# A change to a kernel

A Trainium2 kernel in Tile for eight cores. Each change is traced through the code before it is run; then its result is given, and at the end why.

## The inputs

From the reference program:

~~~python
kernel_name = 'mk_conv_attn_hybrid_d2_conv_nhwc96_eedcf0'
~~~

The reference program's inputs, by name, type and shape, before any split over the cores:

~~~text
x: bfloat16 [64, 55, 55, 96]
L0_conv_raw_kernel: bfloat16 [96, 25, 25]
L0_conv_bias: bfloat16 [96]
L1_attn_w1: bfloat16 [192, 96]
L1_attn_bn1_gamma: bfloat16 [192]
L1_attn_bn1_beta: bfloat16 [192]
L1_attn_bn1_mean: bfloat16 [192]
L1_attn_bn1_var: bfloat16 [192]
L1_attn_r: bfloat16 [192, 192]
L1_attn_i: bfloat16 [192, 192]
L1_attn_rb: bfloat16 [192]
L1_attn_ib: bfloat16 [192]
L1_attn_w2: bfloat16 [96, 192]
L1_attn_bn2_gamma: bfloat16 [96]
L1_attn_bn2_beta: bfloat16 [96]
L1_attn_bn2_mean: bfloat16 [96]
L1_attn_bn2_var: bfloat16 [96]
L1_ffn_W1: bfloat16 [384, 96]
L1_ffn_b1: bfloat16 [384]
L1_ffn_W2: bfloat16 [96, 384]
L1_ffn_b2: bfloat16 [96]
~~~

## The kernel

This version passes the check below. Parts that the changes do not touch are left out, as marked.

~~~python
import numpy as np
import ml_dtypes
import concourse.bass as bass
import concourse.tile as tile
from concourse import mybir
F16 = mybir.dt.float16
F32 = mybir.dt.float32
BF = mybir.dt.bfloat16
U16 = mybir.dt.uint16
U8 = mybir.dt.uint8
A = mybir.AluOpType
AF = mybir.ActivationFunctionType
X = mybir.AxisListType.X
S = 55
C = 96
CP = 98
H = 192
NK = 28
NG = 36
NB = 8
YP = 57
TOK = 2 * YP
def input_shard_spec():
    return {"x": (("core_a", "core_b", "hbm"), None, None, None)}
def _consts():
    ind = np.zeros((81, 19, 19, 19), np.float32)
    for dy in range(9):
        for dx in range(9):
            for qo in range(19):
                qi = qo + dy - 4
                if 0 <= qi < 19:
                    ind[dy * 9 + dx, qo, dx + 5, qi] = 1.0
    n = np.arange(S)
    k1 = np.arange(NK)
    isq = 1.0 / np.sqrt(S)
    ph = 2 * np.pi * np.outer(n, k1) / S
    f = np.zeros((TOK, 2, 2, NK))
    yy = n % 3 * 19 + n // 3
    for b in range(2):
        f[b * YP + yy, 0, b] = np.cos(ph) * isq
        f[b * YP + yy, 1, b] = -np.sin(ph) * isq
    k = k1[:, None] + S * n[None, :]
    th = 2 * np.pi * ((n[:, None, None] * k[None]) % (S * S)) / (S * S)
    d = np.zeros((128, NK, 112))
    d[0:S, :, 0:S] = np.cos(th) * isq
    d[64:64 + S, :, 0:S] = np.sin(th) * isq
    d[0:S, :, 56:56 + S] = -np.sin(th) * isq
    d[64:64 + S, :, 56:56 + S] = np.cos(th) * isq
    e = np.zeros((112, NK, 110))
    tk = th.transpose(2, 1, 0)
    e[0:S, :, 0:S] = np.cos(tk) * isq * 0.5
    e[56:56 + S, :, 0:S] = -np.sin(tk) * isq * 0.5
    e[0:S, :, S:] = np.sin(tk) * isq * 0.5
    e[56:56 + S, :, S:] = np.cos(tk) * isq * 0.5
    w = np.where(k1 == 0, 1.0, 2.0)[:, None]
    fi = np.zeros((NK, 2, 2, 2, YP))
    for b in range(2):
        fi[:, b, 0, b, 0:S] = np.cos(ph.T) * w * isq
        fi[:, b, 1, b, 0:S] = -np.sin(ph.T) * w * isq
        fi[0, b, 1, b, 0:S] = 1.0
    sel = np.zeros((5, 19, 2, 3, 5, TOK))
    for b in range(2):
        for py in range(3):
            for r in range(5):
                for q in range(19):
                    sel[r, q, b, py, r, b * YP + 3 * q + py] = 1.0
    im = np.zeros((C, CP))
    im[:, :C] = np.eye(C)
# ... lines 69 to 79 stand in the diff
        "eyeb": np.eye(128).astype(ml_dtypes.bfloat16),
    }
class Ctx:
    pass
# ... lines 84 to 96 stand in the diff
def _rsqrt(nc, out, v, scale=1.0, eps=1e-5):
    nc.vector.tensor_scalar(v, v, scale, eps, A.mult, A.add)
    nc.scalar.activation(v, v, AF.Sqrt)
    nc.vector.reciprocal(out, v)
# ... lines 101 to 107 stand in the diff
    for i, nm in enumerate(("gamma", "var", "beta", "mean")):
        ld(out=pv[:, i, :], in_=ins["L1_attn_bn1_" + nm][:].rearrange("(i p) -> p i", p=96))
    s1 = wp.tile([96, 2], F32, name="s1")
    b1 = wp.tile([96, 2], F32, name="b1")
    nc.vector.tensor_copy(s1[:], pv[:, 1, :])
    _rsqrt(nc, s1[:], s1[:])
    nc.vector.tensor_tensor(s1[:], s1[:], pv[:, 0, :], A.mult)
    nc.vector.tensor_tensor(b1[:], pv[:, 3, :], s1[:], A.mult)
    nc.vector.tensor_tensor(b1[:], pv[:, 2, :], b1[:], A.subtract)
    wf = wp.tile([96, 2, C], F32, name="wf")
    wm = wp.tile([96, 2], F32, name="wm")
    wa = wp.tile([96, 2, CP], F16, name="wa")
    for i in range(2):
        nc.vector.tensor_scalar(wf[:, i, :], wl[:, i, :], s1[:, i:i + 1], None, A.mult)
    nc.vector.tensor_reduce(wm[:], wf[:], X, A.add)
    nc.vector.tensor_scalar(wm[:], wm[:], 1.0 / C, None, A.mult)
    for i in range(2):
        nc.vector.tensor_scalar(wa[:, i, 0:C], wf[:, i, :], wm[:, i:i + 1], None, A.subtract)
    nc.vector.tensor_copy(wa[:, :, C], b1[:])
    nc.vector.memset(wa[:, :, C + 1:CP], 0.0)
    k.w1T = cp.tile([128, H], F16, name="w1T")
    nc.vector.memset(k.w1T[96:128], 0.0)
    ps = k.psum.tile([128, 2, 1024], F16, name="ps", tag="ps")
    for i in range(2):
        nc.tensor.transpose(ps[0:97, 0, i * 96:i * 96 + 96], wa[:, i, 0:97], cs["eye"][0:96, 0:96])
    nc.scalar.copy(k.w1T[0:97], ps[0:97, 0, 0:H])
    w2l = wp.tile([96, H], BF, name="w2l")
    ld(out=w2l[:], in_=ins["L1_attn_w2"][:, :])
    qv = wp.tile([96, 4], BF, name="qv")
    for i, nm in enumerate(("gamma", "var", "beta", "mean")):
        ld(out=qv[:, i:i + 1], in_=ins["L1_attn_bn2_" + nm][:].unsqueeze(1))
    s2 = wp.tile([96, 1], F32, name="s2")
    b2 = wp.tile([96, 1], F32, name="b2")
    nc.vector.tensor_copy(s2[:], qv[:, 1:2])
    _rsqrt(nc, s2[:], s2[:])
    nc.vector.tensor_tensor(s2[:], s2[:], qv[:, 0:1], A.mult)
    nc.vector.tensor_tensor(b2[:], qv[:, 3:4], s2[:], A.mult)
    nc.vector.tensor_tensor(b2[:], qv[:, 2:3], b2[:], A.subtract)
    w2d = wp.tile([96, 384], F16, name="w2d")
    nc.vector.memset(w2d[:], 0.0)
    nc.vector.tensor_scalar(w2d[:, 0:H], w2l[:], s2[:], None, A.mult)
    nc.vector.tensor_copy(w2d[:, 320:384], w2d[:, 128:H])
    b2h = wp.tile([96, 1], F16, name="b2h")
    nc.vector.tensor_copy(b2h[:], b2[:])
    ps2 = k.psum.tile([128, 2, 512], F32, name="ps", tag="ps")
    for i in range(3):
        nc.tensor.matmul(ps2[:, 0, i * CP:(i + 1) * CP], lhsT=w2d[:, i * 128:(i + 1) * 128], rhs=cs["im"][:],
                         start=True, stop=True)
    nc.tensor.matmul(ps2[0:CP, 1, 0:1], lhsT=cs["im"][:], rhs=b2h[:], start=True, stop=True)
    k.w2T = cp.tile([128, 3 * CP], F16, name="w2T")
    flat = ps2[:, 0, 0:3 * CP]
    nc.scalar.activation(k.w2T[:], flat, AF.Copy)
    k.b2c = cp.tile([CP, 1], F32, name="b2c")
    nc.vector.tensor_copy(k.b2c[:], ps2[0:CP, 1, 0:1])
    k.one = cp.tile([CP, S], F16, name="one")
    nc.vector.memset(k.one[:], 1.0)
    k.ones = cp.tile([128, 128], F16, name="ones")
    nc.vector.memset(k.ones[:], 1.0)
    prm = wp.tile([128, 2, 4], BF, name="prm")
    for i, nm in enumerate(("r", "i")):
        t = ins["L1_attn_" + nm]
        ld(out=prm[:, 0, i:i + 1], in_=bass.AP(t, 0, [[H + 1, 128], [1, 1]]))
        for q in range(2):
            ld(out=prm[q * 64:q * 64 + 64, 1, i:i + 1], in_=bass.AP(t, 128 * (H + 1), [[H + 1, 64], [1, 1]]))
    for i, nm in enumerate(("rb", "ib")):
        t = ins["L1_attn_" + nm]
        ld(out=prm[:, 0, 2 + i:3 + i], in_=t[0:128].unsqueeze(1))
        for q in range(2):
            ld(out=prm[q * 64:q * 64 + 64, 1, 2 + i:3 + i], in_=t[128:192].unsqueeze(1))
    k.prm = cp.tile([128, 2, 4], F32, name="prmf")
    nc.vector.tensor_copy(k.prm[:], prm[:])
    fl = wp.tile([128, 3, C + 1], BF, name="fl")
    ld(out=fl[:, :, 0:C], in_=ins["L1_ffn_W1"][:, :].rearrange("(i p) c -> p i c", p=128))
    ld(out=fl[:, :, C:C + 1], in_=ins["L1_ffn_b1"][:].rearrange("(i p o) -> p i o", p=128, o=1))
    fh = wp.tile([128, 3, C + 1], F16, name="fh")
    fq = wp.tile([128, 3, C + 1], F16, name="fq")
    nc.vector.tensor_copy(fh[:], fl[:])
    _quant(nc.vector, fq[:], fh[:])
    gl = wp.tile([96, 384], BF, name="gl")
    ld(out=gl[:], in_=ins["L1_ffn_W2"][:, :])
    gh = wp.tile([96, 384], F16, name="gh")
    gq = wp.tile([96, 384], F16, name="gq")
    nc.vector.tensor_copy(gh[:], gl[:])
    _quant(nc.vector, gq[:], gh[:])
    ps3 = k.psum.tile([128, 2, 1024], F16, name="ps", tag="ps")
    for i in range(3):
        nc.tensor.transpose(ps3[0:97, 0, i * 128:(i + 1) * 128], fq[:, i, :], cs["eye"][:])
        nc.tensor.transpose(ps3[:, 1, i * C:(i + 1) * C], gq[:, i * 128:(i + 1) * 128], cs["eye"][0:96, 0:96])
    k.f1T = cp.tile([128, 384], F16, name="f1T")
    nc.vector.memset(k.f1T[96:128], 0.0)
    k.f2T = cp.tile([128, 3, C], F16, name="f2T")
    nc.scalar.copy(k.f1T[0:97], ps3[0:97, 0, 0:384])
    nc.scalar.copy(k.f2T[:], ps3[:, 1, 0:3 * C].rearrange("p (a b) -> p a b", a=3))
    hl = wp.tile([1, C], BF, name="hl")
    ld(out=hl[:], in_=ins["L1_ffn_b2"][:].unsqueeze(0))
    hh = wp.tile([1, C], F16, name="hh")
    k.fb2 = cp.tile([128, 4, C], F16, name="fb2")
    nc.vector.memset(k.fb2[:], 0.0)
    nc.vector.tensor_copy(hh[:], hl[:])
    for i in range(4):
        _quant(nc.vector, k.fb2[0:1, i, :], hh[:])
def _evac(k, out, in_, n, relu=False):
    nc = k.nc
    ca, cv = 0.84 * n + 60, 1.05 * n + 70
    if k.la + ca <= k.lv + cv:
        k.la += ca
        if relu:
            nc.scalar.activation(out, in_, AF.Relu)
        else:
            nc.scalar.copy(out, in_)
    else:
        k.lv += cv
        if relu:
            nc.vector.tensor_scalar(out, in_, 0.0, None, A.max)
        else:
# ... lines 223 to 396 stand in the diff
        sd = k.sp.tile([128, 3, 14, 2, 56], F16, name="sd", bufs=1)
        for i in range(3):
            ab = k.sp.tile([128, 14, 112], F16, name="ab")
            for q0 in (0, 8):
                n = 8 if q0 == 0 else 6
                ps = k.psum.tile([128, 2, 512], F32, name="ps", tag="ps")
                hn2 = n // 2
                for q in range(n):
                    k1 = half * 14 + q0 + q
# ... lines 406 to 415 stand in the diff
                yield
            pc = 0 if i < 2 else 1
            rd, idg, rb, ib = (k.prm[:, pc, j:j + 1] for j in range(4))
            a_, b_ = ab[:, :, 0:56], ab[:, :, 56:112]
            W = 14 * 56
            tsef = k.sp.tile([128, 5, 14, 56], F16, name="tsef")
            nc.vector.tensor_scalar(tsef[:, 0], a_, rd, rb, A.mult, A.add)
            nc.scalar.activation(tsef[:, 1], b_, AF.Abs, scale=idg)
            nc.vector.tensor_scalar(tsef[:, 2], a_, idg, ib, A.mult, A.add)
            nc.vector.tensor_scalar(tsef[:, 3], b_, rd, None, A.mult)
            t, s, e, f, p = (tsef[:, j].rearrange("p a b -> p (a b)") for j in range(5))
            k.la += 840
            k.lv += 4000
            yield
            nc.vector.tensor_tensor(p, e, f, A.add)
            nc.vector.tensor_tensor(f, e, f, A.subtract)
            nc.vector.tensor_tensor(s, t, s, A.max)
            nc.vector.tensor_tensor(s, t, s, A.add)
            nc.vector.tensor_scalar(tsef[:, 3:5].rearrange("p a b c -> p (a b c)"),
                                    tsef[:, 3:5].rearrange("p a b c -> p (a b c)"), 0.0, None, A.max)
            nc.vector.tensor_scalar(sd[:, i, :, 0, :], tsef[:, 1], 0.0, None, A.max)
            nc.vector.tensor_tensor(sd[:, i, :, 1, :], tsef[:, 4], tsef[:, 3], A.subtract)
            yield
        for q0 in range(half * 14, half * 14 + 14, 4):
            nq = min(4, half * 14 + 14 - q0)
            ps = k.psum.tile([128, 2, 512], F32, name="ps", tag="ps")
            for q in range(nq):
                kk = q0 + q - half * 14
                o = ps[0:112, q // 2, q % 2 * 2 * CP:(q % 2 + 1) * 2 * CP]
                nc.tensor.matmul(o, lhsT=sd[:, 2, kk].rearrange("p s w -> p (s w)"), rhs=k.w2T[:, CP:3 * CP],
                                 start=True, stop=False)
                for b in range(2):
                    nc.tensor.matmul(o[:, b * CP:(b + 1) * CP], lhsT=sd[:, b, kk].rearrange("p s w -> p (s w)"),
                                     rhs=k.w2T[:, 0:CP], start=False, stop=(b == 1))
            if nq == 4:
                _evac(k, Yp[:, 2 * q0:2 * q0 + 8, :].rearrange("p (a n) c -> p a (n c)", a=2), ps[0:112, :, 0:4 * CP], 8 * CP)
# ... lines 452 to 476 stand in the diff
            nc.vector.tensor_copy(Ct[:, x0 + a:x0 + a + m, :].rearrange("p x c -> p (x c)"), ps[0:112, a // 10, 0:m * CP])
            k.lv += 0.53 * m * CP + 70
        yield
NCH = 7
class Chunk:
    pass
def _tail_stages(k, emit):
    nc, cs, tp = k.nc, k.cs, k.tp
    def load(ch):
        ch.tl = k.tl[ch.g % len(k.tl)]
        for b in range(2):
            nc.sync.dma_start(out=ch.tl[b * YP:b * YP + S, 0:ch.n, :], in_=k.tD[2 * ch.pr + b, :, ch.x0:ch.x0 + ch.n, :])
    def inv(ch):
        n, x0 = ch.n, ch.x0
        ps = k.psum.tile([128, 2, 512], F32, name="pt", tag="pt")
        ch.t2 = t2 = tp.tile([TOK, 8, CP], F16, name="t2", bufs=10)
        for a in range(0, n, 4):
            m = min(4, n - a)
            o = ps[0:TOK, a // 4, 0:m * CP]
            nc.tensor.matmul(o, lhsT=cs["fi"][:], rhs=k.Ct[ch.pr][:, x0 + a:x0 + a + m, :].rearrange("p x c -> p (x c)"),
                             start=True, stop=False)
            ov = o.rearrange("p (x c) -> p x c", c=CP)
            nc.tensor.matmul(ov[:, :, C], lhsT=cs["eye"][0:TOK, 0:TOK], rhs=k.mt[:, ch.pr, x0 + a:x0 + a + m],
                             start=False, stop=False)
            nc.tensor.matmul(ov[:, :, 0:C], lhsT=cs["eye"][0:TOK, 0:TOK], rhs=ch.tl[:, a:a + m, :],
                             start=False, stop=True)
        if n == 8:
            _evac(k, t2[:].rearrange("p (a x) c -> p a (x c)", a=2), ps[0:TOK, :, 0:4 * CP], 8 * CP)
        else:
            for a in range(0, n, 4):
                m = min(4, n - a)
                _evac(k, t2[:, a:a + m, :].rearrange("p x c -> p (x c)"), ps[0:TOK, a // 4, 0:m * CP], m * CP)
    def cen(ch):
        n = ch.n
        ch.xc = tp.tile([TOK, 8, C], F16, name="xc", bufs=3)
        nc.gpsimd.tensor_tensor(ch.xc[:, 0:n], ch.t2[:, 0:n, 0:C], ch.t2[:, 0:n, C:C + 1].broadcast_to([TOK, n, C]), A.subtract)
        ch.sq = tp.tile([TOK, 8, C], BF, name="sq2")
        nc.gpsimd.tensor_tensor(ch.sq[:, 0:n], ch.xc[:, 0:n], ch.xc[:, 0:n], A.mult)
    def var(ch):
        n = ch.n
        ch.v = tp.tile([TOK, 8], F32, name="v", bufs=3)
        nc.vector.tensor_reduce(ch.v[:, 0:n], ch.sq[:, 0:n], X, A.add)
        nc.vector.tensor_scalar(ch.v[:, 0:n], ch.v[:, 0:n], 1.0 / C, 1e-5, A.mult, A.add)
        nc.scalar.activation(ch.v[:, 0:n], ch.v[:, 0:n], AF.Sqrt)
        k.lv += 1100
        k.la += 60
    def nrm(ch):
        n = ch.n
        nc.vector.reciprocal(ch.v[:, 0:n], ch.v[:, 0:n])
        ch.xn = tp.tile([TOK, 8, C], F16, name="xn")
        nc.gpsimd.tensor_tensor(ch.xn[:, 0:n], ch.xc[:, 0:n], ch.v[:, 0:n].unsqueeze(2).broadcast_to([TOK, n, C]), A.mult)
    def qx(ch):
        n = ch.n
        _quant(nc.vector, ch.xn[:, 0:n], ch.xn[:, 0:n])
        ch.xT = k.xT[ch.g % 2]
        ps = k.psum.tile([128, 2, 1024], F16, name="pt", tag="pt")
        for i in range(n):
            nc.tensor.transpose(ps[0:C, 0, i * TOK:(i + 1) * TOK], ch.xn[:, i, :], cs["eye"][0:TOK, 0:TOK])
        nc.vector.tensor_copy(ch.xT[0:C, 0:n, :].rearrange("p x t -> p (x t)"), ps[0:C, 0, 0:n * TOK])
        k.lv += 900
    def f1(ch, blk):
        n = ch.n
        if blk == 0:
            ch.hq = tp.tile([128, 3, 8 * TOK], F16, name="hq", bufs=2)
        hid = ch.hq
        ps = k.psum.tile([128, 2, 512], F32, name="pt", tag="pt")
# ... lines 543 to 546 left out
        if n == 8:
            _evac(k, hid[:, blk, :].rearrange("p (a t) -> p a t", a=2), ps[:, :, 0:4 * TOK], 8 * TOK, relu=True)
        else:
            for a in range(0, n, 4):
                m = min(4, n - a)
                _evac(k, hid[:, blk, a * TOK:(a + m) * TOK], ps[:, a // 4, 0:m * TOK], m * TOK, relu=True)
    def qh(ch):
        n = ch.n
        _quant(nc.vector, ch.hq[:, :, 0:n * TOK], ch.hq[:, :, 0:n * TOK])
        k.lv += 800
    def f2(ch):
        n = ch.n
        ps = k.psum.tile([128, 2, 512], F32, name="pt", tag="pt")
        ch.y = y = tp.tile([TOK, 8, C], F16, name="y")
# ... lines 561 to 569 left out
        if n == 8:
            _evac(k, y[:].rearrange("p (a x) c -> p a (x c)", a=2), ps[0:TOK, :, 0:4 * C], 8 * C)
        else:
            for a in range(0, n, 4):
                m = min(4, n - a)
                _evac(k, y[:, a:a + m, :].rearrange("p x c -> p (x c)"), ps[0:TOK, a // 4, 0:m * C], m * C)
    def fin(ch):
        n = ch.n
        ot = tp.tile([TOK, 8, C], BF, name="ot", bufs=2)
        nc.gpsimd.tensor_tensor(ot[:, 0:n], ch.y[:, 0:n], ch.t2[:, 0:n, 0:C], A.add)
        emit(ch.pr, ot, ch.x0, n)
    return [(load, 0), (inv, 2), (cen, 3), (var, 4), (nrm, 5), (qx, 6), (lambda c: f1(c, 0), 7), (lambda c: f1(c, 1), 7),
            (lambda c: f1(c, 2), 7), (qh, 8), (f2, 9), (fin, 10)]
def _pipeline(k, emit):
    npair = NB // 2
    res = []
    k.Ct = res
    stages = _tail_stages(k, emit)
    last = max(d for _, d in stages)
    chunks = []
    for pr in range(npair):
        for ci in range(NCH):
            ch = Chunk()
            ch.pr, ch.x0, ch.n, ch.g = pr, ci * 8, min(8, S - ci * 8), len(chunks)
            chunks.append(ch)
    _load_tn(k, 0)
    NS = 14 + 12 + 2 * (3 * 4 + 4) + 7 + 3
    spec = iter(())
    done = 0
    def advance(upto):
        nonlocal done
        while done < upto:
            if next(spec, "end") == "end":
                done = 10 ** 9
                return
            done += 1
    calls = len(stages)
    for step in range(len(chunks) + last):
        if step < 2:
            if step == 0:
                spec = _spectral(k, 0, res)
                advance(10 ** 8)
        t = step - 2
        if 0 <= t < len(chunks) and t % NCH == 0:
            advance(10 ** 8)
            pr = t // NCH + 1
            spec = _spectral(k, pr, res) if pr < npair else iter(())
            done = 0
        si = 0
        for fn, dly in sorted(stages, key=lambda s: -s[1]):
            c = step - dly
            si += 1
            if 0 <= c < len(chunks):
                fn(chunks[c])
            if t >= 0:
                advance(((t % NCH) * calls + si) * NS / (NCH * calls))
    advance(10 ** 8)
def _compute(tc, ins, emit):
    k = Ctx()
    nc = tc.nc
    k.nc, k.tc, k.la, k.lv = nc, tc, 0, 0
    k.late_loads = []
    k.tD = nc.dram_tensor("t_spill", [NB, S, S, C], F16)
    k.tDv = k.tD[:, :, :, :].rearrange("b y x c -> b y (x c)")
    k.tnD = nc.dram_tensor("tn_spill", [NB // 2, C, 60 * TOK], F16)
# ... lines 635 to 653 stand in the diff
                nc.gpsimd.memset(k.tl[i][:], 0.0)
            for i in range(2):
                nc.gpsimd.memset(k.xT[i][96:128], 0.0)
                nc.vector.memset(k.xT[i][96:97], 1.0)
            _pipeline(k, emit)
def kernel(tc, ins, outs):
    from concourse.kernels.custom_comms.mesh import tile_mesh_allgather_device
    nc = tc.nc
    out = outs[0][:, :, :, :].rearrange("(r p b) y x c -> p r b (y x c)", r=8, b=2)
    mine = [nc.dram_tensor("mine%d" % i, [2, S * S * C], BF) for i in range(4)]
    every = [nc.dram_tensor("every%d" % i, [8, 2, S * S * C], BF) for i in range(4)]
    def emit(pr, ot, x0, n):
        for b in range(2):
            nc.sync.dma_start(out=mine[pr][b].rearrange("(y x c) -> y x c", y=S, x=S)[:, x0:x0 + n, :],
                              in_=ot[b * YP:b * YP + S, 0:n])
        if x0 + n == S:
            tile_mesh_allgather_device(tc, every[pr][:], mine[pr][:], replica_groups=[list(range(8))])
            nc.sync.dma_start(out=out[pr], in_=every[pr][:])
    _compute(tc, ins, emit)
~~~

## The check

Each version is built for the chip and then run in the instruction-level simulator with its race detector on. The run must end, and the outputs must be finite and agree with the reference within bounds. A version can fail by a data race, a semaphore race, a deadlock, NaN or inf, wrong values, a read of memory that it has not written, or a refusal by the build. The simulator fills memory that was never written with NaN and refuses most reads of bytes that still belong to an earlier tile. Tile gives a tile its slot at its first write; tiles of one tag take their slots in the order in which the code first writes them, while other ready work may be reordered; a deadlock over slots is found when the kernel is built.

## Change 1, to the kernel above

~~~diff
--- before.py
+++ after.py
@@ -69,11 +69,12 @@
     im[:, C] = 1.0 / C
     h = np.float16
     return {
-        "ind": ind.reshape(81, -1).astype(ml_dtypes.bfloat16),
+        "ind": np.pad(ind.reshape(81, -1), ((0, 15), (0, 0))).astype(ml_dtypes.bfloat16),
+        "perm": np.eye(95).reshape(5, 19, 5, 19).transpose(0, 1, 3, 2).reshape(95, 95).astype(h),
         "f": f.reshape(TOK, -1).astype(h),
         "d": d.reshape(128, -1).astype(h),
         "e": e.reshape(112, -1).astype(h),
-        "sel": sel.reshape(95, -1).astype(h),
+        "sel": np.pad(sel.reshape(95, -1), ((0, 0), (0, 14))).astype(h),
         "fi": fi.reshape(112, TOK).astype(h),
         "im": im.astype(h),
         "eye": np.eye(128).astype(h),
@@ -84,13 +85,19 @@
 def _load_consts(k):
     nc, cp = k.nc, k.cpool
     k.cs = {}
-    for name, arr in _consts().items():
+    k.cd = _consts()
+    for name, arr in k.cd.items():
+        if name == "ind":
+            continue
         dt = F16 if arr.dtype == np.float16 else BF
         dr = nc.inline_tensor(arr, "cst_" + name)
-        t = (k.wpool if name in ("ind", "sel") else cp).tile(list(arr.shape), dt, name="c_" + name)
-        eng = nc.sync if name in ("ind", "eyeb") else nc.gpsimd
-        k.late_loads.append((eng, t, dr)) if name not in ("ind", "eyeb") else eng.dma_start(out=t[:], in_=dr[:, :])
+        t = (k.wpool if name in ("sel", "perm") else cp).tile(list(arr.shape), dt, name="c_" + name)
+        if name == "eyeb":
+            nc.sync.dma_start(out=t[:], in_=dr[:, :])
+        else:
+            k.late_loads.append((t, dr))
         k.cs[name] = t
+KI = 128
 MAGIC = 1.5 * 2.0 ** 31
 def _quant(eng, out16, in16):
     eng.tensor_scalar(out16.bitcast(U16), in16.bitcast(U16), MAGIC, MAGIC, A.add, A.subtract)
@@ -101,7 +108,9 @@
 def _prep_weights(k, ins):
     nc, cp, wp = k.nc, k.cpool, k.wpool
     cs = k.cs
-    ld = nc.gpsimd.dma_start
+    for t, dr in k.late_loads:
+        nc.scalar.dma_start(out=t[:], in_=dr[:, :])
+    ld = nc.scalar.dma_start
     wl = wp.tile([96, 2, C], BF, name="wl")
     ld(out=wl[:], in_=ins["L1_attn_w1"][:, :].rearrange("(i p) c -> p i c", p=96))
     pv = wp.tile([96, 4, 2], BF, name="pv")
@@ -223,174 +232,213 @@
             nc.vector.tensor_copy(out, in_)
 def _conv_phase(k, ins):
     nc, cs, tc = k.nc, k.cs, k.tc
+    HB = NB // 2
+    GH = HB * NG
     with tc.tile_pool(name="conv", bufs=1) as vp:
-        G = NB * NG
         kl = vp.tile([C, 625], BF, name="kl")
         nc.scalar.dma_start(out=kl[:], in_=ins["L0_conv_raw_kernel"][:, :, :].rearrange("c a b -> c (a b)"))
-        xu = vp.tile([95, G, C], BF, name="xu")
+        ind = vp.tile([128, 6860], BF, name="ind")
+        ir = nc.inline_tensor(k.cd["ind"], "cst_ind")
+        for i, eng in enumerate((nc.sync, nc.scalar, nc.sync)):
+            eng.dma_start(out=ind[0:96, i * 2287:min(6859, (i + 1) * 2287)], in_=ir[:, i * 2287:min(6859, (i + 1) * 2287)])
+        Tf = vp.tile([128, 3 * C * 95], BF, name="T")
+        T = Tf[:].rearrange("p (d c m) -> p d c m", d=3, c=C)
+        xu = vp.tile([128, 2 * GH, C], BF, name="xu")
+        zr = nc.inline_tensor(np.zeros((1, 3 * C * 95 + 288), ml_dtypes.bfloat16), "cst_zero")
         x = ins["x"]
-        xj = xu[:].rearrange("p (b j x) c -> p b j (x c)", j=4, x=3)
-        nc.vector.memset(xj[:, :, 3, :], 0.0)
-        zd = nc.inline_tensor(np.zeros((5, NB, 24 * C), ml_dtypes.bfloat16), "cst_zero")
-        nc.gpsimd.dma_start(out=xu[18::19].rearrange("p (b g) c -> p b (g c)", g=NG)[:, :, 12 * C:], in_=zd[:, :, :])
-        for j, r, py in [(j, r, py) for j in range(4) for r in range(5 if j < 3 else 3) for py in range(3)]:
+        kT = vp.tile([128, C], BF, name="kT")
+        nc.vector.memset(kT[64:128], 0.0)
+        nc.gpsimd.memset(ind[96:128, :].bitcast(F32), 0.0)
+        nc.gpsimd.memset(xu[96:128, 0:GH].bitcast(F32), 0.0)
+        nc.vector.memset(xu[96:128, GH:].bitcast(F32), 0.0)
+        def zero(dst, np_, *dims):
+            nc.scalar.dma_start(out=dst, in_=bass.AP(zr, 0, [[0, np_]] + [list(d) for d in dims]))
+        zero(Tf[95:96, :], 1, (1, 3 * C * 95))
+        zero(xu[95:96].rearrange("p g c -> p (g c)"), 1, (1, 2 * GH * C))
+        zero(xu[18:95:19].rearrange("p (b g) c -> p b (g c)", g=NG)[:, :, 12 * C:], 5, (0, NB), (1, 24 * C))
+        xg = xu[:].rearrange("p (g j t) c -> p g j (t c)", j=4, t=3)
+        zero(xg[57:76, :, 3, C:], 19, (0, 3 * NB), (1, 2 * C))
+        zero(xg[76:95, :, 3, :], 19, (0, 3 * NB), (1, 3 * C))
+        for n, (j, r, py) in enumerate([(j, r, py) for j in range(4) for r in range(5 if j < 3 else 4) for py in range(3)]):
             nq = 19 if py == 0 else 18
-            src = bass.AP(x, (py * S + 15 * j + 3 * r) * C, [[3 * S * C, nq], [S * S * C, NB], [1, 3 * C]])
+            w = 3 * C if (j, r) != (3, 3) else C
+            src = bass.AP(x, (py * S + 15 * j + 3 * r) * C, [[3 * S * C, nq], [S * S * C, NB], [1, w]])
             dst = xu[r * 19:r * 19 + nq].rearrange("q (b g) c -> q b (g c)", g=NG)
             g0 = (py * 12 + j * 3) * C
-            (nc.sync, nc.scalar)[(py + r) % 2].dma_start(out=dst[:, :, g0:g0 + 3 * C], in_=src)
-        for py in range(3):
-            nq = 19 if py == 0 else 18
-            src = bass.AP(x, (py * S + 54) * C, [[3 * S * C, nq], [S * S * C, NB], [1, C]])
-            dst = xu[57:57 + nq].rearrange("q (b g) c -> q b (g c)", g=NG)
-            nc.sync.dma_start(out=dst[:, :, (py * 12 + 9) * C:(py * 12 + 10) * C], in_=src)
+            (nc.gpsimd if n % 4 == 3 else nc.sync).dma_start(out=dst[:, :, g0:g0 + w], in_=src)
         kt = vp.tile([C, 9, 9], BF, name="kt")
-        nc.vector.tensor_copy(kt[:], kl[:].rearrange("c (a b) -> c a b", a=25)[:, 0::3, 0::3])
-        nc.vector.memset(kt[:, 4, 4:5], 0.0)
+        nc.scalar.copy(kt[:], kl[:].rearrange("c (a b) -> c a b", a=25)[:, 0::3, 0::3])
+        nc.scalar.mul(kt[:, 4, 4:5], kt[:, 4, 4:5], 0.0)
         kps = k.psum.tile([128, 2, 1024], BF, name="ps", tag="ps")
         nc.tensor.transpose(kps[0:81, 0, 0:C], kt[:].rearrange("c a b -> c (a b)"), cs["eyeb"][0:C, 0:C])
-        kT = vp.tile([81, C], BF, name="kT")
-        nc.vector.tensor_copy(kT[:], kps[0:81, 0, 0:C])
+        nc.scalar.copy(kT[0:81], kps[0:81, 0, 0:C])
         cb = vp.tile([95, C], BF, name="cb")
         nc.scalar.dma_start(out=cb[:], in_=ins["L0_conv_bias"][:].partition_broadcast(95))
         cbh = vp.tile([95, C], F16, name="cbh")
         nc.vector.tensor_copy(cbh[:], cb[:])
-        T = vp.tile([95, 3, C, 95], BF, name="T")
-        iv = cs["ind"][:].rearrange("t (o w) -> t o w", o=19)
+        nc.gpsimd.memset(T[0:95, 2, :, 0:19], 0.0)
+        nc.vector.memset(Tf[96:128, :].bitcast(F32), 0.0)
+        k.lv += 13000
+        iv = ind[:, 0:6859].rearrange("t (o w) -> t o w", o=19)
         for d in range(3):
-            for m0 in range(0, 95, 10):
-                n = min(10, 95 - m0)
+            ms = range(0, 95) if d == 1 else range(0, 76) if d == 0 else range(19, 95)
+            for m0 in range(ms[0], ms[-1] + 1, 10):
+                n = min(10, ms[-1] + 1 - m0)
                 tp = k.psum.tile([128, 2, 512], F32, name="ps", tag="ps")
                 for m in range(m0, m0 + n):
                     r0, q0 = m // 19, m % 19
                     R0 = 5 * (d - 1) - r0 + 9
                     nc.tensor.matmul(tp[0:95, (m - m0) // 5, (m - m0) % 5 * C:((m - m0) % 5 + 1) * C],
-                                     lhsT=iv[:, q0, R0 * 19:R0 * 19 + 95], rhs=kT[:], start=True, stop=True)
+                                     lhsT=iv[0:KI, q0, R0 * 19:R0 * 19 + 95], rhs=kT[0:KI], start=True, stop=True)
                 if n == 10:
                     src = tp[0:95, :, 0:480].rearrange("p a (m c) -> p a m c", c=C)
-                    dst = T[:, d, :, m0:m0 + n].rearrange("p c (a m) -> p a m c", a=2)
+                    dst = T[0:95, d, :, m0:m0 + n].rearrange("p c (a m) -> p a m c", a=2)
+                    _evac(k, dst, src, 96 * n)
                 else:
-                    src = tp[0:95, 0, 0:480].rearrange("p (m c) -> p m c", c=C)
-                    dst = T[:, d, :, m0:m0 + n].rearrange("p c m -> p m c")
-                _evac(k, dst, src, 96 * n)
-        u = xu[:].bitcast(F16)
-        st = k.psum.tile([128, 2, 512], F32, name="ps", tag="ps")
-        xv = xu[:].rearrange("p (b j) c -> p b j c", j=12)
-        CH = 6
-        sq = None
-        for c0 in range(0, C, 2):
-            cp_ = k.psum.tile([128, 2, 512], F32, name="ps", tag="ps")
-            for i in range(2):
-                c = c0 + i
-                o = cp_[0:95, i, 0:G]
-                ov = o.rearrange("p (b j) -> p b j", j=12)
-                nc.tensor.matmul(o, lhsT=T[:, 1, c, :], rhs=xu[:, :, c], start=True, stop=False)
-                nc.tensor.matmul(ov[:, :, 3:12], lhsT=T[:, 0, c, :], rhs=xv[:, :, 0:9, c], start=False, stop=False)
-                nc.tensor.matmul(ov[:, :, 0:9], lhsT=T[:, 2, c, :], rhs=xv[:, :, 3:12, c], start=False, stop=True)
-            nc.vector.scalar_tensor_tensor(
-                u[:, :, c0:c0 + 2].rearrange("p g c -> p c g"), cp_[0:95, :, 0:G], 1.0,
-                xu[:, :, c0:c0 + 2].rearrange("p g c -> p c g"), A.add, A.mult)
-            if (c0 + 2) % CH == 0:
-                a = c0 + 2 - CH
-                nc.vector.tensor_tensor(u[:, :, a:a + CH], u[:, :, a:a + CH],
-                                        cbh[:, a:a + CH].unsqueeze(1).broadcast_to([95, G, CH]), A.add)
-                sq = k.vpool2.tile([95, CH, G], BF, name="sq")
-                nc.scalar.activation(sq[:], u[:, :, a:a + CH].rearrange("p g c -> p c g"), AF.Square)
-                for c in range(a, a + CH):
-                    nc.tensor.matmul(st[0:95, 0, 0:G], lhsT=cs["eye"][0:95, 0:95], rhs=u[:, :, c],
+                    for a in range(0, n, 5):
+                        e = min(5, n - a)
+                        _evac(k, T[0:95, d, :, m0 + a:m0 + a + e].rearrange("p c m -> p m c"),
+                              tp[0:95, a // 5, 0:e * C].rearrange("p (m c) -> p m c", c=C), 96 * e)
+        uf = xu[:].bitcast(F16)
+        mean = vp.tile([95, GH], F32, name="mean")
+        var = vp.tile([95, GH], F32, name="var")
+        m2 = vp.tile([95, GH], F32, name="m2")
+        rs = vp.tile([95, GH], F16, name="rs")
+        mh = vp.tile([95, GH], F16, name="mh")
+        sts = {}
+        def conv(hf):
+            xs = xu[:, hf * GH:(hf + 1) * GH, :]
+            u = uf[:, hf * GH:(hf + 1) * GH, :]
+            xv = xs.rearrange("p (b j) c -> p b j c", j=12)
+            st = sts[hf] = k.psum.tile([128, 2, 512], F32, name="st", tag="st", bufs=1)
+            def stats(sq, a):
+                for c in range(a, a + 6):
+                    nc.tensor.matmul(st[0:95, 0, 0:GH], lhsT=cs["eye"][:, 0:95], rhs=u[:, :, c],
                                      start=(c == 0), stop=(c == C - 1))
-                    nc.tensor.matmul(st[0:95, 1, 0:G], lhsT=cs["eyeb"][0:95, 0:95], rhs=sq[:, c - a, :],
+                    nc.tensor.matmul(st[0:95, 1, 0:GH], lhsT=cs["eyeb"][:, 0:95], rhs=sq[:, c - a, :],
                                      start=(c == 0), stop=(c == C - 1))
-        mean = vp.tile([95, G], F32, name="mean")
-        var = vp.tile([95, G], F32, name="var")
-        m2 = vp.tile([95, G], F32, name="m2")
-        rs = vp.tile([95, G], F16, name="rs")
-        nc.vector.tensor_scalar(mean[:], st[0:95, 0, 0:G], 1.0 / C, None, A.mult)
-        nc.vector.tensor_tensor(m2[:], mean[:], mean[:], A.mult)
-        nc.vector.scalar_tensor_tensor(var[:], st[0:95, 1, 0:G], 1.0 / C, m2[:], A.mult, A.subtract)
-        nc.vector.tensor_scalar(var[:], var[:], 0.0, None, A.max)
-        with nc.allow_low_precision("unit-scale factor"):
-            _rsqrt(nc, rs[:], var[:])
-        mh = vp.tile([95, G], F16, name="mh")
-        nc.vector.tensor_copy(mh[:], mean[:])
-        sv = cs["sel"][:].rearrange("p (b y r t) -> p b y r t", b=2, y=3, r=5)
-        mps = k.psum.tile([128, 2, 512], F32, name="ps", tag="ps")
-        for pr in range(NB // 2):
-            for r in range(5):
-                for b in range(2):
-                    for py in range(3):
-                        g0 = (2 * pr + b) * NG + py * 12
-                        nc.tensor.matmul(mps[0:TOK, 0, (pr * 5 + r) * 12:(pr * 5 + r + 1) * 12],
-                                         lhsT=sv[:, b, py, r, :], rhs=mh[:, g0:g0 + 12],
-                                         start=(b == 0 and py == 0), stop=(b == 1 and py == 2))
-            nc.vector.tensor_copy(k.mt[:, pr].rearrange("p (j r x) -> p j r x", r=5, x=3),
-                                  mps[0:TOK, 0, pr * 60:(pr + 1) * 60].rearrange("p (r j x) -> p j r x", r=5, x=3))
-        for j, r, py in [(j, r, py) for j in range(4) for r in range(5 if j < 3 else 3) for py in range(3)]:
-            nq = 19 if py == 0 else 18
-            dst = bass.AP(k.tD, (py * S + 15 * j + 3 * r) * C, [[3 * S * C, nq], [S * S * C, NB], [1, 3 * C]])
-            src = u[r * 19:r * 19 + nq].rearrange("q (b g) c -> q b (g c)", g=NG)
-            g0 = (py * 12 + j * 3) * C
-            nc.sync.dma_start(out=dst, in_=src[:, :, g0:g0 + 3 * C])
-        for py in range(3):
-            nq = 19 if py == 0 else 18
-            dst = bass.AP(k.tD, (py * S + 54) * C, [[3 * S * C, nq], [S * S * C, NB], [1, C]])
-            src = u[57:57 + nq].rearrange("q (b g) c -> q b (g c)", g=NG)
-            nc.sync.dma_start(out=dst, in_=src[:, :, (py * 12 + 9) * C:(py * 12 + 10) * C])
-        for b in range(NB):
-            gs = slice(b * NG, (b + 1) * NG)
-            tn = k.vpool2.tile([95, NG, C], F16, name="tn")
-            (nc.gpsimd if b % 4 == 3 else nc.vector).tensor_tensor(
-                tn[:], u[:, gs, :], rs[:, gs].unsqueeze(2).broadcast_to([95, NG, C]), A.mult)
-            if b % 2 == 0:
-                tt = k.vpool2.tile([C, 12, 5, 2, 3, 19], F16, name="tt")
-            for hf in range(2):
-                tp = k.psum.tile([128, 2, 1024], F16, name="ps", tag="ps")
-                for i in range(18):
-                    jp, py = hf * 6 + i // 3, i % 3
-                    nc.tensor.transpose(tp[0:C, i // 9, i % 9 * 96:i % 9 * 96 + 95], tn[:, py * 12 + jp, :],
-                                        cs["eye"][0:95, 0:95])
-                for a in range(2):
-                    j0 = hf * 6 + a * 3
-                    for py in range(3):
-                        _evac(k, tt[:, j0:j0 + 3, :, b % 2, py, :],
-                              tp[0:C, a, 0:864].rearrange("p (j y t) -> p j y t", y=3, t=96)[:, :, py, 0:95]
-                              .rearrange("p j (r q) -> p j r q", r=5), 285)
-            if b % 2 == 1:
-                nc.scalar.dma_start(out=k.tnD[b // 2], in_=tt[:].rearrange("p j r b y q -> p (j r b y q)"))
+            prev = None
+            for c0 in range(0, C, 6):
+                cp_ = k.psum.tile([128, 2, 512], F32, name="ps", tag="ps")
+                for i in range(6):
+                    c = c0 + i
+                    o = cp_[0:95, i // 3, i % 3 * GH:(i % 3 + 1) * GH]
+                    ov = o.rearrange("p (b j) -> p b j", j=12)
+                    nc.tensor.matmul(o, lhsT=T[:, 1, c, :], rhs=xs[:, :, c], start=True, stop=False)
+                    nc.tensor.matmul(ov[0:76, :, 3:12], lhsT=T[:, 0, c, 0:76], rhs=xv[:, :, 0:9, c], start=False, stop=False)
+                    nc.tensor.matmul(ov[:, :, 0:9], lhsT=T[:, 2, c, :], rhs=xv[:, :, 3:12, c], start=False, stop=True)
+                if prev is not None:
+                    stats(*prev)
+                ub = u[0:95, :, c0:c0 + 6]
+                nc.vector.scalar_tensor_tensor(
+                    ub.rearrange("p g (a c) -> p a c g", a=2), cp_[0:95, :, 0:3 * GH].rearrange("p a (c g) -> p a c g", c=3),
+                    1.0, xs[0:95, :, c0:c0 + 6].rearrange("p g (a c) -> p a c g", a=2), A.add, A.mult)
+                nc.vector.tensor_tensor(ub, ub, cbh[:, c0:c0 + 6].unsqueeze(1).broadcast_to([95, GH, 6]), A.add)
+                sq = k.vpool2.tile([128, 6, GH], BF, name="sq")
+                nc.scalar.activation(sq[:], u[:, :, c0:c0 + 6].rearrange("p g c -> p c g"), AF.Square)
+                k.lv += 1500
+                k.la += 800
+                prev = (sq, c0)
+                yield
+            stats(*prev)
+        def spill():
+            for n, (j, r, py) in enumerate([(j, r, py) for j in range(4) for r in range(5 if j < 3 else 4) for py in range(3)]):
+                nq = 19 if py == 0 else 18
+                w = 3 * C if (j, r) != (3, 3) else C
+                dst = bass.AP(k.tD, (py * S + 15 * j + 3 * r) * C, [[3 * S * C, nq], [S * S * C, NB], [1, w]])
+                src = uf[r * 19:r * 19 + nq].rearrange("q (b g) c -> q b (g c)", g=NG)
+                g0 = (py * 12 + j * 3) * C
+                nc.sync.dma_start(out=dst, in_=src[:, :, g0:g0 + w])
+        def post(hf):
+            st = sts[hf]
+            u = uf[:, hf * GH:(hf + 1) * GH, :]
+            nc.vector.tensor_scalar(mean[:], st[0:95, 0, 0:GH], 1.0 / C, None, A.mult)
+            nc.vector.tensor_tensor(m2[:], mean[:], mean[:], A.mult)
+            nc.vector.scalar_tensor_tensor(var[:], st[0:95, 1, 0:GH], 1.0 / C, m2[:], A.mult, A.subtract)
+            nc.vector.tensor_scalar(var[:], var[:], 0.0, None, A.max)
+            with nc.allow_low_precision("unit-scale factor"):
+                _rsqrt(nc, rs[:], var[:])
+            nc.vector.tensor_copy(mh[:], mean[:])
+            yield
+            for b in range(HB):
+                gs = slice(b * NG, (b + 1) * NG)
+                tn = k.vpool2.tile([95, NG, C], F16, name="tn")
+                (nc.gpsimd if (b % 2 if hf == 0 else b == 1) else nc.vector).tensor_tensor(
+                    tn[:], u[0:95, gs, :], rs[:, gs].unsqueeze(2).broadcast_to([95, NG, C]), A.mult)
+                yield
+                if b % 2 == 0:
+                    tt = k.vpool2.tile([C, 12, 2, 285], F16, name="tt")
+                for h in range(2):
+                    tp = k.psum.tile([128, 2, 1024], F16, name="ps", tag="ps")
+                    for i in range(18):
+                        jp, py = h * 6 + i // 3, i % 3
+                        nc.tensor.transpose(tp[0:C, i // 9, i % 9 * 96:i % 9 * 96 + 95], tn[:, py * 12 + jp, :], cs["perm"][:])
+                    for a in range(2):
+                        _evac(k, tt[:, h * 6 + a * 3:h * 6 + a * 3 + 3, b % 2, :].rearrange("p j (y t) -> p j y t", y=3),
+                              tp[0:C, a, 0:864].rearrange("p (j y t) -> p j y t", j=3, y=3)[:, :, :, 0:95], 650)
+                    yield
+                if b % 2 == 1:
+                    nc.sync.dma_start(out=k.tnD[hf * 2 + b // 2], in_=tt[:].rearrange("p j b t -> p (j b t)"))
+            mps = k.psum.tile([128, 2, 512], F32, name="ps", tag="ps")
+            for p2 in range(HB // 2):
+                for r in range(5):
+                    for b in range(2):
+                        for py in range(3):
+                            g0 = (2 * p2 + b) * NG + py * 12
+                            nc.tensor.matmul(mps[:, 0, (p2 * 5 + r) * 12:(p2 * 5 + r + 1) * 12],
+                                             lhsT=cs["sel"][:, ((b * 3 + py) * 5 + r) * TOK:((b * 3 + py) * 5 + r) * TOK + 128], rhs=mh[:, g0:g0 + 12],
+                                             start=(b == 0 and py == 0), stop=(b == 1 and py == 2))
+                nc.vector.tensor_copy(k.mt[:, hf * 2 + p2].rearrange("p (j r x) -> p j r x", r=5, x=3),
+                                      mps[0:TOK, 0, p2 * 60:(p2 + 1) * 60].rearrange("p (r j x) -> p j r x", r=5, x=3))
+            yield
+        def run(*gens):
+            gens = list(gens)
+            while gens:
+                for g in list(gens):
+                    if next(g, "end") == "end":
+                        gens.remove(g)
+        run(conv(0))
+        _prep_weights(k, ins)
+        run(post(0), conv(1))
+        spill()
+        run(post(1))
 def _load_tn(k, pr):
-    k.nc.sync.dma_start(out=k.tnT[0:C].rearrange("p x t -> p (x t)"), in_=k.tnD[pr])
+    k.nc.sync.dma_start(out=k.tnT[0:C, 0:60 * TOK], in_=k.tnD[pr])
 def _spectral(k, pr, res):
     nc, cs = k.nc, k.cs
     mid, tnT = k.mid, k.tnT
-    hT = mid.tile([TOK, 64, H], F16, name="hT", tag="m0")
-    nc.gpsimd.memset(hT[:, S:64, :], 0.0)
+    hT = mid.tile([TOK, H, 64], F16, name="hT", tag="m0")
+    nc.gpsimd.memset(hT[:, :, S:64], 0.0)
     for x0 in range(0, S, 4):
         n = min(4, S - x0)
         ps = k.psum.tile([128, 2, 512], F32, name="ps", tag="ps")
         for x in range(x0, x0 + n):
             j, r, px = x // 15, x % 15 // 3, x % 3
             i = x - x0
-            nc.tensor.matmul(ps[0:TOK, i // 2, i % 2 * H:(i % 2 + 1) * H],
-                             lhsT=tnT[:, (j * 3 + px) * 5 + r, :], rhs=k.w1T[:], start=True, stop=True)
+            o = (j * 3 + px) * 5 * TOK + r
+            nc.tensor.matmul(ps[:, i // 2, i % 2 * H:(i % 2 + 1) * H],
+                             lhsT=tnT[:, o:o + 636:5], rhs=k.w1T[:], start=True, stop=True)
         if n == 4:
-            _evac(k, hT[:, x0:x0 + n, :].rearrange("p (a x) h -> p a (x h)", a=2), ps[0:TOK, :, 0:2 * H], 4 * H, relu=True)
+            _evac(k, hT[:, :, x0:x0 + n].rearrange("p h (a x) -> p a x h", a=2),
+                  ps[0:TOK, :, 0:2 * H].rearrange("p a (x h) -> p a x h", x=2), 4 * H, relu=True)
         else:
             for a in range(0, n, 2):
                 m = min(2, n - a)
-                _evac(k, hT[:, x0 + a:x0 + a + m, :].rearrange("p x h -> p (x h)"),
-                      ps[0:TOK, a // 2, 0:m * H], m * H, relu=True)
+                _evac(k, hT[:, :, x0 + a:x0 + a + m].rearrange("p h x -> p x h"),
+                      ps[0:TOK, a // 2, 0:m * H].rearrange("p (x h) -> p x h", x=m), m * H, relu=True)
         yield
     if pr + 1 < NB // 2:
         _load_tn(k, pr + 1)
-    Af = mid.tile([128, H, 56], F16, name="Af", tag="m1")
+    Af = mid.tile([128, 56, H], F16, name="Af", tag="m1")
     for hh in range(0, H, 16):
         ps = k.psum.tile([128, 2, 512], F32, name="ps", tag="ps")
         for i in range(16):
             for ri in range(2):
                 nc.tensor.matmul(ps[ri * 64:ri * 64 + 64, i // 8, i % 8 * 56:i % 8 * 56 + 56],
-                                 lhsT=hT[:, :, hh + i], rhs=cs["f"][:, ri * 56:(ri + 1) * 56],
+                                 lhsT=hT[:, hh + i, :], rhs=cs["f"][:, ri * 56:(ri + 1) * 56],
                                  start=True, stop=True, tile_position=(0, ri * 64))
-        _evac(k, Af[:, hh:hh + 16, :].rearrange("p (a h) w -> p a (h w)", a=2), ps[:, :, 0:448], 896)
+        _evac(k, Af[:, :, hh:hh + 16].rearrange("p w (a h) -> p a h w", a=2),
+              ps[:, :, 0:448].rearrange("p a (h w) -> p a h w", h=8), 896)
         yield
     Yp = mid.tile([112, 56, CP], F16, name="Yp", tag="m0")
     for half in range(2):
@@ -406,10 +454,10 @@
                     o = ps[:, q // hn2, q % hn2 * 112:(q % hn2 + 1) * 112]
                     rhs = cs["d"][:, k1 * 112:(k1 + 1) * 112]
                     if i < 2:
-                        nc.tensor.matmul(o, lhsT=Af[:, 0:128, i * NK + k1], rhs=rhs, start=True, stop=True)
+                        nc.tensor.matmul(o, lhsT=Af[:, i * NK + k1, 0:128], rhs=rhs, start=True, stop=True)
                     else:
                         for b in range(2):
-                            nc.tensor.matmul(o[b * 64:b * 64 + 64], lhsT=Af[:, 128:H, b * NK + k1], rhs=rhs,
+                            nc.tensor.matmul(o[b * 64:b * 64 + 64], lhsT=Af[:, b * NK + k1, 128:H], rhs=rhs,
                                              start=True, stop=True, tile_position=(0, b * 64))
                 nc.scalar.copy(ab[:, q0:q0 + n, :].rearrange("p (a k) w -> p a (k w)", a=2), ps[:, :, 0:hn2 * 112])
                 k.la += 0.84 * n * 112 + 60
@@ -452,25 +500,27 @@
             else:
                 _evac(k, Yp[:, 2 * q0:2 * q0 + 4, :].rearrange("p n c -> p (n c)"), ps[0:112, 0, 0:4 * CP], 4 * CP)
             yield
-    Bz = mid.tile([CP, NK, 2, 110], F16, name="Bz", tag="m1")
+    Bz = mid.tile([CP, S * 112 + 16], F16, name="Bz", tag="m1")
+    bx = Bz[:, 0:S * 112].rearrange("p (x k b r) -> p k b r x", k=NK, b=2, r=2)
+    nc.gpsimd.memset(Bz[:, S * 112:], 0.0)
     for q0 in range(0, NK, 4):
         ps = k.psum.tile([128, 2, 512], F32, name="ps", tag="ps")
         for q in range(8):
             k1, b = q0 + q // 2, q % 2
             nc.tensor.matmul(ps[0:CP, q // 4, q % 4 * 110:(q % 4 + 1) * 110], lhsT=Yp[:, 2 * k1 + b, :],
                              rhs=cs["e"][:, k1 * 110:(k1 + 1) * 110], start=True, stop=True)
-        _evac(k, Bz[:, q0:q0 + 4].rearrange("p (a k) b w -> p a (k b w)", a=2), ps[0:CP, :, 0:440], 880)
+        _evac(k, Bz[:, 0:S * 112].rearrange("p (x w) -> p w x", w=112)[:, q0 * 4:q0 * 4 + 16].rearrange("p (a w) x -> p a w x", a=2),
+              ps[0:CP, :, 0:440].rearrange("p a (w x) -> p a w x", x=S), 880)
         yield
     for b in range(2):
-        nc.gpsimd.tensor_scalar(Bz[:, 0, b, S:2 * S], k.one[:], k.b2c[:], None, A.mult)
+        nc.gpsimd.tensor_scalar(bx[:, 0, b, 1, :], k.one[:], k.b2c[:], None, A.mult)
     Ct = mid.tile([112, S, CP], F16, name="Ct", tag="Ct", bufs=2)
     res.append(Ct)
-    bv = Bz[:].rearrange("p k b (r x) -> p (k b r) x", r=2)
     for x0 in range(0, S, 20):
         n = min(20, S - x0)
         ps = k.psum.tile([128, 2, 1024], F16, name="ps", tag="ps")
         for i in range(n):
-            nc.tensor.transpose(ps[0:112, i // 10, i % 10 * CP:(i % 10 + 1) * CP], bv[:, :, x0 + i],
+            nc.tensor.transpose(ps[:, i // 10, i % 10 * CP:(i % 10 + 1) * CP], Bz[:, (x0 + i) * 112:(x0 + i) * 112 + 128],
                                 cs["eye"][0:CP, 0:CP])
         for a in range(0, n, 10):
             m = min(10, n - a)
@@ -635,19 +685,17 @@
     with tc.tile_pool(name="cst", bufs=1) as k.cpool:
         k.mt = k.cpool.tile([TOK, NB // 2, 60], F16, name="mt")
         with tc.tile_pool(name="wprep", bufs=1) as k.wpool, tc.tile_pool(name="conv2", bufs=2) as k.vpool2, \
-                tc.tile_pool(name="psum", bufs=4, space=bass.MemoryType.PSUM) as k.psum:
+                tc.tile_pool(name="psum", bufs=3, space=bass.MemoryType.PSUM) as k.psum:
             _load_consts(k)
-            for eng, t, dr in k.late_loads:
-                eng.dma_start(out=t[:], in_=dr[:, :])
-            _prep_weights(k, ins)
             _conv_phase(k, ins)
         with tc.tile_pool(name="mid", bufs=1) as k.mid, \
                 tc.tile_pool(name="sp", bufs=2) as k.sp, tc.tile_pool(name="tp", bufs=2) as k.tp,  \
                 tc.tile_pool(name="per", bufs=1) as pp, \
                 tc.tile_pool(name="psum2", bufs=2, space=bass.MemoryType.PSUM) as k.psum:
-            k.tnT = pp.tile([128, 60, TOK], F16, name="tnT")
-            nc.gpsimd.memset(k.tnT[96:128], 0.0)
-            nc.vector.memset(k.tnT[96:97], 1.0)
+            k.tnT = pp.tile([128, 60 * TOK + 72], F16, name="tnT")
+            one = float(np.array([1, 1], np.float16).view(np.float32)[0])
+            nc.vector.memset(k.tnT[96:128, 0:60 * TOK].bitcast(F32), one)
+            nc.vector.memset(k.tnT[:, 60 * TOK:], 0.0)
             k.xT = [pp.tile([128, 8, TOK], F16, name="xT%d" % i) for i in range(2)]
             k.tl = [pp.tile([TOK, 8, C], F16, name="tl%d" % i) for i in range(4)]
             for i in range(4):
~~~

### Trace

1. Hunks in order.
- `_consts`: `ind` padded to 96 rows, new `perm` [95,95], `sel` padded to 3434 columns.
- `_load_consts`: `ind` skipped, only `eyeb` loaded at once, every other table put in `k.late_loads`.
- `_prep_weights`: issues `late_loads` on the ACT queue first, then its parameter loads.
- `_conv_phase`: own `ind`, `Tf`, `xu` with 128 partitions, zero DMAs, two halves of 144 columns, generators `conv`, `post`, `spill`, PSUM tag "st", and the call to `_prep_weights` moved inside.
- `_spectral`: `hT`, `Af`, `Bz` relaid, 128-wide stationary slices of `tnT` and `Bz`.
- `_compute`: PSUM bufs 4 to 3, load loop and prep call removed, `tnT` flat with 72 extra columns.

2. PSUM space. "ps" has 3 slots of [128,2,512] fp32, 2 banks each: 6. "st" has `bufs=1`: 2 banks. Total 8 of 8, which fits.

3. SBUF space during conv. The conv pool: xu 55296, T 54720, ind 13720, kl 1250, mean/var/m2 1728, rs/mh 576, kT/kt/cb/cbh about 740, so about 128030. conv2 twice: 2 x (sq 1728 + tn 6912 + tt 13680) = 44640, less the half-partition question, which does not matter. wprep is about 14260 and cst about 17560. The sum is about 204490, about 205,000 with each tile padded to 32 bytes, of about 212,800 bytes, leaving about 7,800. Fits.

4. `ind`. Three DMAs cover columns 0 to 2287, 2287 to 4574 and 4574 to 6859 of rows 0 to 95. Rows 96 to 127 come from the memset. Column 6859 of rows 0 to 95 stays unwritten; is it read? `ind[:, 0:6859]` is the only view, and its largest slice is R0=13, R 13 to 17, ending at column 342 of a 361-wide row. It is not read.

5. `kT`. `memset(kT[64:128])` then `nc.scalar.copy(kT[0:81], ...)`: all 128 rows are written, and the overlapping rows 64 to 80 are ordered by Tile.

6. `T`. d=1 writes m 0 to 94. d=0 writes 0 to 75 and is read as `T[:, 0, c, 0:76]`. d=2 writes 19 to 94, with `memset(T[0:95, 2, :, 0:19])` for the rest. Is the omitted part really zero? For d=0 and r0=4, R0=0 and rows R 0 to 4 hold nothing, because `dx + 5` starts at 5. For d=2 and r0=0, R0=14 lies above 13. Both are zero. Row 95 comes from the zero DMA and rows 96 to 127 from the memset. Tail trips: d=0, m0=70, n=6 is split into 5 and 1, matching `(m - m0) // 5`.

7. `xu`. First trip j=0, r=0, py=0: rows 0 to 18, w=288. Middle trip j=2, r=4: columns start at 39 of 55. Last region j=3, r=3: w=96, one column (x=54). The rest of j=3 for r=3 and r=4 is zeroed by the `xg` writes, [19,24,192] and [19,24,288]; row 18 of each block for py 1 and 2 is zeroed by `xu[18:95:19]`. Row 95 is zeroed, and 96 to 127 are memset. Every row that K=128 reads is written.

8. conv matmuls, c0=0. Each bank holds three regions of 144 fp32, 432 of 512. The start of i=1 clears the bits of the bank after i=0 has finished its three matmuls, and the Trainium skill's PSUM page says that only bits are cleared, so the data of i=0 survives. The matmul on `ov[0:76]` adds onto columns whose bits the first one set. Sound.

9. Stats in `conv(0)`. At c0=6 `prev` is set and `stats` issues `nc.tensor.matmul(st[0:95, 0, 0:GH], lhsT=cs["eye"][:, 0:95], rhs=u[:, :, c], ...)`. Who has written `cs["eye"]` by then? In `_load_consts` the only immediate DMA is under `if name == "eyeb"`; "eye" goes through `k.late_loads.append((t, dr))`. The loop that issued these loads in `_compute` is removed. Its replacement is `for t, dr in k.late_loads:` at the head of `_prep_weights`.

10. When is `_prep_weights` called? `_compute` now calls `_load_consts(k)` and then `_conv_phase(k, ins)`. There the order is `run(conv(0))`, then `_prep_weights(k, ins)`, then `run(post(0), conv(1))`. Is `conv(0)` perhaps lazy past that call? `run` loops `next(g, "end")` until the generator ends, so all 16 trips and the final `stats(*prev)` are traced before `_prep_weights` starts. 96 matmuls therefore read `cs["eye"]` before its first write in code order.

11. Could Tile bring the load forward? It derives dependencies from trace order: the later DMA is a write after those reads, so it waits for them. The tile also gets its slot only at its first write, so the reads precede even its slot. The bytes are unwritten on every schedule.

12. The other early uses. `cs["eyeb"]` in the kernel transpose and the square sums is loaded at once. `perm` and `sel` are used only in `post`, after `_prep_weights`. `w1T` and the rest are used later still: in `_prep_weights` after the loads, in `_spectral` and in `_tail_stages`. Only "eye" is exposed.

13. "st" with one slot: `post(0)` reads `sts[0]` in its first segment, before `conv(1)` first writes the new tile in its second trip. No cycle over the slot arises.

14. `tt` and `tnT`: element jp*570 + b*285 + y*95 + q*5 + r, read from `o` with step 5 for 128 values. The largest `o` is 5133 at x=54, ending at 5768, inside 6912. `perm` sends r*19+q to q*5+r, which agrees. `sel`: the last slice begins at 29*114 = 3306 and ends at 3434, exactly its width.

15. `Bz`: the slice at x=54 ends at 6048+128 = 6176 = 55*112+16, and the tail is memset. Its index order k, b, r matches row 4k+2b+r of the 112-row view, and `fi` [28,2,2] follows the same order.

16. Weighing. Layouts, halves and space hold. The one fault is certain on every schedule and comes first: the stats matmuls of `conv(0)` read the identity table before anything loads it. The forecast is a read of never-written memory, reported either when the tile without a write is read or when the simulator reaches it; a build refusal or NaN are the lesser alternatives for the same cause.

Verdict before the run: it reads memory that it has not written, or goes out of bounds (chance of passing: 4 in 100).

### Result

The version read memory that it had not written, or went out of bounds.

~~~text
concourse.bass_interp.WorkerFailure: Worker process crashed during simulation: 1 (exit code 1), 2 (exit code 1), 3 (exit code 1), 4 (exit code 1), 5 (exit code 1), 6 (exit code 1), 7 (exit code 1), 8 (exit code 1)
Worker 1 raised RuntimeError: Attempt to read data for sbuf tensor c_eye_114 (id: 14) accessed memory that's uninitialized
(The other workers' errors are in this exception's `raised`, and on stderr.)
~~~

## Trying a fix

Steps 9 to 11 found this fault: `c_eye_114`, read uninitialized in worker 1, is the tile `cs["eye"]` of the `stats` matmuls. A repair must trace its load before `run(conv(0))`. Sending "eye" with "eyeb" in `_load_consts` leaves `_prep_weights` where the change put it.

~~~diff
--- before.py
+++ after.py
@@ -93,5 +93,5 @@
         dr = nc.inline_tensor(arr, "cst_" + name)
         t = (k.wpool if name in ("sel", "perm") else cp).tile(list(arr.shape), dt, name="c_" + name)
-        if name == "eyeb":
+        if name in ("eye", "eyeb"):
             nc.sync.dma_start(out=t[:], in_=dr[:, :])
         else:
~~~

The identity load now precedes every reader in code order, so Tile makes the 96 reads in `conv(0)` wait for it. The table keeps its pool and its 256 bytes per partition, and leaves `late_loads`, so it is written once. `perm` and `sel` are still loaded before `post`. The remaining risk is a fault that the crash hid: the interleaved halves, the padded operands or the new spectral layouts; their counts and index orders agree on paper. Chance of passing: 86 in 100.

The patched version passed the check.

The run confirms that with "eye" loaded beside "eyeb" all first reads find written bytes, and that no hidden fault failed the check; the patched version was not run on a chip. The patch cures the fault and keeps the moved `_prep_weights` call, giving up only the deferral of one table. The cause's "must trace its load before `run(conv(0))`" is too strict: inside `conv(0)`, ahead of its first `stats`, would also serve.

## Why change 1 failed

The deciding rule is the check's: a matmul's read of never-written memory is refused, and Tile orders accesses to the same bytes as the code traces them. Before the change, `_compute` ran the `late_loads` loop ahead of `_prep_weights` and `_conv_phase`, which protected this table.

A chip would be harmed too (not run). The matmuls would multiply by whatever SBUF held, so unless those bytes happened to be the identity, the channel sums and mean of the first half of the batch would be wrong. The second half comes after the load.

The trace in hindsight. The forecast was right, and by the true cause. Steps 9 to 11 decided it.

Steps 7 and 14 hold false numbers, neither of which changes the outcome. Step 7 says "columns start at 39 of 55" for j=2, r=4; 15*2 + 3*4 is 42. Step 14 says "The largest `o` is 5133 at x=54". At x=53, j=3, px=2 and r=2 give 11*570 + 2 = 6272, and the last element read is 6272 + 127*5 = 6907, still inside 6912. Step 1 also lists `spill` among the generators; it has no `yield` and is called plainly as `spill()`, which does not touch the fault either.

The result settles step 16's doubt: the simulator met the read, and the build did not refuse it. The pass of the patched version supports the closings on space, slots and layouts. The trace named no second fault, and none showed.

To carry over. When a change moves the first write of a tile, such as a constant's load, or moves its first reader or the call that holds either, list each such tile's first reader in traced order, with generators drained where `run` drains them, and check that the write is traced earlier. Tile orders a later load behind the reads and does not bring it forward.
